# A change to a kernel

A Trainium2 kernel in raw Bass. Each change is traced through the code before it is run; then its result is given, and at the end why.

## The inputs

From the reference program:

~~~python
kernel_name = 'mk_xattn_ffn_d1_seqx_r8_6e47cb'
~~~

The reference program's inputs, by name, type and shape:

~~~text
x: float32 [4, 256, 128]
ctx_1024: float32 [4, 512, 128]
L0_xattn_cos: float32 [512, 32]
L0_xattn_sin: float32 [512, 32]
L0_xattn_ln_lat_g: float32 [128]
L0_xattn_ln_lat_b: float32 [128]
L0_xattn_ln_ctx_g: float32 [128]
L0_xattn_ln_ctx_b: float32 [128]
L0_xattn_Wq: float32 [128, 1024]
L0_xattn_Wkv: float32 [128, 2048]
L0_xattn_Wo: float32 [1024, 128]
L0_xattn_bo: float32 [128]
L0_ffn_gamma1: float32 [128]
L0_ffn_Wq: float32 [128, 128]
L0_ffn_bq: float32 [128]
L0_ffn_Wdown: float32 [128, 64]
L0_ffn_bdown: float32 [64]
L0_ffn_Wup: float32 [64, 256]
L0_ffn_bup: float32 [256]
L0_ffn_Wo: float32 [128, 128]
L0_ffn_bo: float32 [128]
L0_ffn_gamma2: float32 [128]
L0_ffn_Wg: float32 [128, 8]
L0_ffn_bg: float32 [8]
L0_ffn_We: float32 [8, 128, 128]
~~~

## The kernel

This version passes the check below. Parts that the changes do not touch are left out, as marked.

~~~python
import concourse.bass as bass
from concourse import mybir
from contextlib import ExitStack
fp32 = mybir.dt.float32
fp32r = mybir.dt.float32r
ALU = mybir.AluOpType
ACT = mybir.ActivationFunctionType
AX = mybir.AxisListType.X
NB = 4
NT = 256
NS = 512
D = 128
H = 16
DH = 64
HALF = DH // 2
INNER = H * DH
PAIRS = H // 2
NPAIR = NB * PAIRS
TT = NT // 128
SC = NS // 128
LN_EPS = 1e-5
RMS_EPS = 1e-6
SCALE = DH ** -0.5
EXP_LOW = 1.6701700790245659e-05
EXP_HIGH = 59874.141715197818
G = 16
GD = D // G
L = 64
NE = 8
SCALE2 = GD ** -0.5
KV_AHEAD = 2
LAST_SLOT = NPAIR + 2 * PAIRS
POST_STEPS = {
    (0, "c"): "norm0", (1, "a"): "norm1", (1, "b"): "norm2", (1, "c"): "norm3", (2, "a"): "out_proj",
    (2, "c"): "h_T", (3, "a"): "query_down", (3, "c"): "keyval2", (8, "a"): "o_T", (8, "b"): "out_proj2",
    (10, "b"): "h2_T", (11, "b"): "gate", (12, "a"): "moe0", (12, "c"): "moe1", (13, "a"): "moe2", (13, "c"): "moe3",
}
PREP_STEPS = {(4, "b"): "ctx_T", (5, "b"): "lat_T"}
FIRST_STEPS = [("ctx_T", 0), ("cos_T", 0), ("sin_T", 0), ("lat_T", 0)]
def side_step(slot, pos):
    for b in range(NB):
        name = POST_STEPS.get((slot - PAIRS * (b + 1), pos))
        if name:
            return name, b
        name = PREP_STEPS.get((slot - PAIRS * (b - 1), pos)) if b else None
        if name:
            return name, b
    return None
TAIL_BANKS = {
    ("moe1", NB - 2): 1, ("moe3", NB - 2): 1,
    ("norm0", NB - 1): 1, ("norm1", NB - 1): 2, ("norm2", NB - 1): 3, ("norm3", NB - 1): 4, ("out_proj", NB - 1): 5,
    ("h_T", NB - 1): 2, ("query_down", NB - 1): 3, ("keyval2", NB - 1): 4, ("o_T", NB - 1): 2,
    ("out_proj2", NB - 1): 3, ("h2_T", NB - 1): 4, ("gate", NB - 1): 5,
    ("moe0", NB - 1): 0, ("moe1", NB - 1): 1, ("moe2", NB - 1): 2, ("moe3", NB - 1): 3,
}
SIDE_BANKS = 6
def side_order():
    steps = list(FIRST_STEPS)
    for slot in range(-KV_AHEAD, LAST_SLOT):
        for pos in "abc":
            if side_step(slot, pos):
                steps.append(side_step(slot, pos))
    order, used = {}, [0] * SIDE_BANKS
    for step in steps:
        k = TAIL_BANKS.get(step, 0)
        order[step] = (k, used[k])
        used[k] += 1
    return order
SIDE = side_order()
def value_units(slot):
    b, p = divmod(slot, PAIRS)
    if p >= PAIRS - 2 and b + 1 < NB:
        first = 8 * (b + 1) + 2 * (p - (PAIRS - 2))
        return [first, first + 1]
    if 1 <= p <= 4 and 0 <= b < NB:
        return [8 * b + 3 + p]
    return []
def value_units_before(slot):
    return sum(len(value_units(s)) for s in range(-KV_AHEAD, slot))
def xattn_ffn(nc, x, ctx, cos, sin, ln_lat_g, ln_lat_b, ln_ctx_g, ln_ctx_b, Wq, Wkv, Wo, bo,
              gamma1, f_Wq, f_bq, f_Wdown, f_bdown, f_Wup, f_bup, f_Wo, f_bo, gamma2, f_Wg, f_bg, f_We, out):
    es = ExitStack()
    with es:
        def sb(name, shape, dt=fp32):
            return es.enter_context(nc.sbuf_tensor(name, shape, dt))
        def pb(name):
            return es.enter_context(nc.psum_tensor(name, [128, 512], fp32))
        def sem(name):
            return es.enter_context(nc.semaphore(name))
        x_in = sb("x_in", [128, NB * TT, D])
        ctx_in = sb("ctx_in", [128, 2, SC, D])
        cos_in = sb("cos_in", [128, SC, HALF])
# ... lines 93 to 169 left out
        gden = sb("gden", [128, TT])
        gate = sb("gate", [128, TT, NE])
        half_p = sb("half_p", [128, SC])
        sc_bank = [pb(f"sc{i}") for i in range(2)]
# ... lines 174 to 178 left out
        ld = {n: sem(f"ld_{n}") for n in ("wk", "trig", "x", "wv", "wq", "bias", "wo", "ffn")}
        ld_ctx = [sem(f"ld_ctx{b}") for b in range(NB)]
        ld_vec = [sem(f"ld_vec{i}") for i in range(6)]
        s_const = sem("s_const")
# ... lines 183 to 247 left out
        def f(ap):
            return ap.bitcast(fp32)
        block = es.enter_context(nc.Block())
        def made(name, b):
            k, n = SIDE[name, b]
            return s_side[k], n + 1
        def taken(name, b):
            k, n = SIDE[name, b]
            return s_side_free[k], n + 1
        @block.sync
        def _(sp):
# ... lines 259 to 261 left out
            def load_ctx(b):
                if b >= 2:
                    sp.wait_ge(s_ctxn, b - 1)
                sp.dma_start(ctx_in[:, b % 2, :, :], ctx_v[:, SC * b:SC * b + SC, :]).then_inc(ld_ctx[b], 16)
# ... lines 266 to 278 left out
            for dst, row in ((bo_r, bo), (fbo_r, f_bo), (fbq_r, f_bq), (fbup_r, f_bup), (fbg_r, f_bg)):
                sp.dma_start(dst[:, :], row.rearrange("(a n) -> a n", a=1).to_broadcast([128, row.shape[0]]))\
                    .then_inc(ld["bias"], 16)
            for b in range(2, NB):
                load_ctx(b)
            for b in range(NB):
                if b < NB - 1:
                    sp.wait_ge(s_y, TT * (b + 1))
                else:
                    sp.wait_ge(s_mix, TT * NE)
                sp.dma_start(out_v[b], x_in[:, TT * b:TT * b + TT, :]).then_inc(s_out, 16)
            sp.wait_ge(s_out, 16 * NB)
        @block.tensor
        def _(pe):
            def split3(out_ap, w_hi, w_lo, m_hi, m_lo):
                nc.tensor.matmul(out_ap, w_hi, m_hi, start=True, stop=False)
                nc.tensor.matmul(out_ap, w_hi, m_lo, start=False, stop=False)
                return nc.tensor.matmul(out_ap, w_lo, m_hi, start=False, stop=True)
# ... lines 297 to 310 left out
            def queries(j):
                b, p = divmod(j, PAIRS)
                if p == 0:
                    pe.wait_ge(s_latT, b + 1)
                if j == 0:
                    pe.wait_ge(s_wq, 2)
                if j:
                    pe.wait_ge(s_qlo, j)
                for h in range(2):
                    w = wqD[:, :, 2 * p + h, :, :].rearrange("k s t d -> k s (t d)")
                    last = split3(pj_q[:, h * NT:(h + 1) * NT], w[:, 0, :], w[:, 1, :], latT[:, 0, :], latT[:, 1, :])
                last.then_inc(s_qproj, 1)
            def values(n, slot):
                b, unit = divmod(n, 8)
                half, c = divmod(unit, SC)
                if n == 0:
                    pe.wait_ge(s_wv, 1)
                if n >= 2:
                    pe.wait_ge(s_v, n - 1)
                pe.wait_ge(s_kmul, 2 * min(slot + KV_AHEAD + 1, NPAIR))
                rows = slice(128 * c, 128 * c + 128)
                cols = slice(512 * half, 512 * half + 512)
                split3(pj_k[n % 2][:, :], ctxT[:, 0, rows], ctxT[:, 1, rows], wvS[:, 0, cols], wvS[:, 1, cols])\
                    .then_inc(s_vproj, 1)
# ... lines 335 to 348 left out
            def times_values(j):
                b, p = divmod(j, PAIRS)
                pe.wait_ge(s_clip, 2 * j + 2)
                pe.wait_ge(s_v, 8 * b + (4 if p < PAIRS // 2 else 8))
                if j:
                    pe.wait_ge(s_u, j)
                for c in range(SC):
                    for h in range(2):
                        col = 128 * p + DH * h
                        last = nc.tensor.matmul(pv_bank[DH * h:DH * h + DH, 0:NT], v[:, c, col:col + DH],
                                                e[:, (2 * j + h) % 4, c, :], start=(c == 0), stop=(c == SC - 1))
                last.then_inc(s_pv, 1)
            def sums(j):
# ... lines 362 to 365 left out
                else:
                    pe.wait_ge(s_clip, 2 * j + 2)
                    source, chunks = e, SC
                if p == 1 and b:
                    pe.wait_ge(s_rec, b)
                if j == 1:
                    pe.wait_ge(s_const, 2)
                w = sum_rows[:, 24 - 8 * (p // 2):56 - 8 * (p // 2)]
                for c in range(chunks):
                    for g in range(4):
                        last = nc.tensor.matmul(sum_bank[32 * g:32 * g + 32, 0:NT], w,
                                                source[:, (2 * (j - 1) + g) % 4, c, :],
                                                start=(p == 1 and c == 0), stop=(p == PAIRS - 1 and c == chunks - 1))
                last.then_inc(s_sum, 1)
            def transposes(side, tiles):
                for t, tile in enumerate(tiles):
                    last = nc.tensor.transpose(side[:, 128 * t:128 * t + 128], tile, ident[:, :])
                return last
            def side_product(name, b):
                k, n = SIDE[name, b]
                side = side_banks[k]
                source = {"out_proj": "norm3", "query_down": "h_T", "keyval2": "query_down", "out_proj2": "o_T",
                          "gate": "h2_T"}.get(name)
                if source:
                    pe.wait_ge(*taken(source, b))
# ... lines 391 to 396 left out
                elif k >= 4:
                    pe.wait_ge(s_kmul, 2 * NPAIR)
                    pe.wait_ge(s_v, 8 * NB)
                if name == "ctx_T":
                    if b == 0:
# ... lines 402 to 411 left out
                elif name.startswith("norm"):
                    if name == "norm0":
                        pe.wait_ge(s_recS, b + 1)
                    if name == "norm0" and b == 0:
                        pe.wait_ge(s_spread, 1)
                    for i in range(2):
# ... lines 418 to 420 left out
                        last = nc.tensor.matmul(dst, spread[:, p, :], recS[:, 1, :], start=False, stop=True)
                elif name == "out_proj":
                    if b == 0:
                        pe.wait_ge(ld["wo"], 16)
                    for t in range(TT):
                        for p in range(PAIRS):
                            last = nc.tensor.matmul(side[:, t * D:(t + 1) * D], on[:, p, 128 * t:128 * t + 128],
                                                    wo[:, p, :], start=(p == 0), stop=(p == PAIRS - 1))
                elif name == "h_T":
                    pe.wait_ge(s_hn, b + 1)
                    last = transposes(side, [hn[:, t, :] for t in range(TT)])
                elif name == "query_down":
                    if b == 0:
                        pe.wait_ge(ld["ffn"], 16 * 6)
# ... lines 435 to 437 left out
                    last = nc.tensor.matmul(side[0:L, NT:2 * NT], fwdown[:, :], hT[:, :], start=True, stop=True)
                elif name == "keyval2":
                    for t in range(TT):
                        last = nc.tensor.matmul(side[:, 2 * D * t:2 * D * (t + 1)], dT[:, 128 * t:128 * t + 128],
                                                fwup[:, :], start=True, stop=True)
                elif name == "o_T":
                    pe.wait_ge(s_o2, b + 1)
                    last = transposes(side, [o2[:, t, :] for t in range(TT)])
                elif name == "out_proj2":
                    for t in range(TT):
                        last = nc.tensor.matmul(side[:, t * D:(t + 1) * D], oT[:, 128 * t:128 * t + 128], fwo[:, :],
                                                start=True, stop=True)
                elif name == "h2_T":
                    pe.wait_ge(s_hn2, b + 1)
                    last = transposes(side, [hn2[:, t, :] for t in range(TT)])
                elif name == "gate":
                    for t in range(TT):
                        last = nc.tensor.matmul(side[:, t * NE:(t + 1) * NE], h2T[:, 128 * t:128 * t + 128], fwg[:, :],
# ... lines 456 to 461 left out
            def side_at(slot, pos):
                step = side_step(slot, pos)
                if step:
                    side_product(*step)
            for name, b in FIRST_STEPS:
                side_product(name, b)
            for slot in range(-KV_AHEAD, LAST_SLOT):
                if slot + KV_AHEAD < NPAIR:
                    keys(slot + KV_AHEAD)
                if 0 <= slot < NPAIR:
                    scores(slot, 0)
                if 2 <= slot <= NPAIR and slot % 2 == 0:
                    sums(slot - 1)
                side_at(slot, "a")
# ... lines 476 to 486 left out
        def _(act):
            def own(ins):
                own.n += 1
                ins.then_inc(own_act, 1)
                act.wait_ge(own_act, own.n)
# ... lines 492 to 495 left out
            def key_hi(j):
                act.wait_ge(s_krot, j + 1)
                if j >= 3:
                    act.wait_ge(s_score, 4 * (j - 3) + 4)
                for h in range(2):
                    rows = slice(DH * h, DH * h + DH)
                    nc.scalar.activation(ks[rows, j % 3, h, :], krot[rows, j % 2, :], ACT.Copy).then_inc(s_khi, 1)
            def query_hi(j):
                act.wait_ge(s_qproj, j + 1)
                if j >= 2:
                    act.wait_ge(s_score, 4 * (j - 2) + 4)
                nc.scalar.activation(qs[:, j % 2, 0, :, :].rearrange("p h n -> p (h n)"), pj_q[:, :], ACT.Copy)\
                    .then_inc(s_qhi, 1)
            def value_copy(n):
                b, unit = divmod(n, 8)
                half, c = divmod(unit, SC)
                act.wait_ge(s_vproj, n + 1)
                if b:
                    act.wait_ge(s_pv, PAIRS * (b - 1) + (PAIRS // 2 if half == 0 else PAIRS))
                nc.scalar.activation(v[:, c, 512 * half:512 * half + 512], pj_k[n % 2][:, :], ACT.Copy).then_inc(s_v, 1)
            def exps(j, h):
                for half in range(2):
                    n = 4 * j + 2 * h + half
                    act.wait_ge(s_score, n + 1)
                    if j >= 2 and h == 0 and half == 0:
                        act.wait_ge(s_pv, j - 1)
                        act.wait_ge(s_esum, 2 * (j - 1))
                    nc.scalar.activation(e[:, (2 * j + h) % 4, 2 * half:2 * half + 2, :].rearrange("p c n -> p (c n)"),
                                         sc_bank[n % 2][:, :], ACT.Exp, scale=SCALE).then_inc(s_exp, 1)
            def attention_copy(j):
                act.wait_ge(s_pv, j + 1)
                if j >= PAIRS:
                    act.wait_ge(*taken(f"norm{j % PAIRS // 2}", j // PAIRS - 1))
                nc.scalar.activation(u[:, j % PAIRS, :], pv_bank[:, 0:NT], ACT.Copy).then_inc(s_u, 1)
            def side_taken(slot, pos):
                step = side_step(slot, pos)
                if step:
                    take(*step)
            def take(name, b):
                k = SIDE[name, b][0]
                side, free = side_banks[k], s_side_free[k]
                if name == "ctx_T":
                    act.wait_ge(*made(name, b))
                    if b == 0:
                        act.wait_ge(ld_vec[0], 16)
                        act.wait_ge(ld_vec[1], 16)
                    else:
                        act.wait_ge(s_ctxT, b)
                    nc.scalar.activation(ctxT_f[:, :], side[:, :], ACT.Identity, scale=CTX_G, bias=CTX_B)\
                        .then_inc(free, 1)
                elif name in ("cos_T", "sin_T"):
                    act.wait_ge(*made(name, b))
                    dst = cosT if name == "cos_T" else sinT
                    nc.scalar.activation(dst[:, :], side[:, :], ACT.Copy).then_inc(free, 1)
                elif name == "lat_T":
                    act.wait_ge(*made(name, b))
                    if b == 0:
                        act.wait_ge(ld_vec[2], 16)
                        act.wait_ge(ld_vec[3], 16)
                    else:
                        act.wait_ge(s_latT, b)
                    nc.scalar.activation(latT_f[:, :], side[:, 0:NT], ACT.Identity, scale=LAT_G, bias=LAT_B)\
                        .then_inc(free, 1)
                elif name == "h_T":
                    if b == 0:
                        act.wait_ge(ld_vec[4], 16)
                    act.wait_ge(*made(name, b))
                    nc.scalar.activation(hT[:, :], side[:, 0:NT], ACT.Copy, scale=GAM1).then_inc(free, 1)
                elif name == "query_down":
                    if b == 0:
                        act.wait_ge(ld["bias"], 16 * 6)
                    act.wait_ge(s_q2, b + 1)
                    nc.scalar.activation(dT[:, :], side[0:L, NT:2 * NT], ACT.Identity, bias=bdown_c[:, :])\
                        .then_inc(free, 1)
                elif name == "o_T":
                    act.wait_ge(*made(name, b))
                    nc.scalar.activation(oT[:, :], side[:, 0:NT], ACT.Copy).then_inc(free, 1)
                elif name == "h2_T":
                    if b == 0:
                        act.wait_ge(ld_vec[5], 16)
                    act.wait_ge(*made(name, b))
                    nc.scalar.activation(h2T[:, :], side[:, 0:NT], ACT.Copy, scale=GAM2).then_inc(free, 1)
                elif name.startswith("moe") and b < NB - 1:
                    t, half = divmod(int(name[3]), 2)
                    if name == "moe0":
                        act.wait_ge(s_gate, b + 1)
                    if half == 0 and b:
                        act.wait_ge(s_y, TT * (b - 1) + t + 1)
                    act.wait_ge(*made(name, b))
                    for i in range(4):
                        last = nc.scalar.activation(moe[:, t, 4 * half + i, :], side[:, D * i:D * i + D], ACT.Copy,
                                                    scale=gate[:, t, 4 * half + i:4 * half + i + 1])
                        last.then_inc(free if i == 3 else s_moe, 1)
            act.wait_ge(ld["wk"], 16)
            nc.scalar.activation(wkA[:, 0, :], wk_in, ACT.Copy).then_inc(s_wkhi, 1)
            for name, b in FIRST_STEPS[:3]:
                take(name, b)
            act.wait_ge(ld["wq"], 16)
            wq_twice = wq_in.rearrange("k (h d) -> k h d", h=H)
            for t in range(2):
                nc.scalar.activation(wqD[:, 0, :, t, :], wq_twice, ACT.Copy).then_inc(s_wqhi, 1)
            take(*FIRST_STEPS[3])
            act.wait_ge(ld["wv"], 16)
            nc.scalar.activation(wvS[:, 0, :], wv_in, ACT.Copy).then_inc(s_wvhi, 1)
            def second_layer(slot):
                for b in range(NB):
                    r = slot - PAIRS * (b + 1)
                    if r in (5, 6):
                        t = r - 5
                        act.wait_ge(s_attm, TT * b + t + 1)
                        a = att[:, t, :, :].rearrange("p h g -> p (h g)")
                        nc.scalar.activation(a, a, ACT.Exp, scale=SCALE2).then_inc(s_atte, 1)
            def gate_exps(slot):
                for b in range(NB):
                    if slot - PAIRS * (b + 1) == 11:
                        act.wait_ge(s_glm, b + 1)
                        a = gl[:, :, :].rearrange("p t n -> p (t n)")
                        nc.scalar.activation(a, a, ACT.Exp).then_inc(s_gle, 1)
            for slot in range(-KV_AHEAD, LAST_SLOT):
                if 0 <= slot < NPAIR:
                    exps(slot, 0)
                side_taken(slot, "a")
                second_layer(slot)
                if 0 <= slot + 1 < NPAIR:
                    query_hi(slot + 1)
                if 0 <= slot < NPAIR:
                    exps(slot, 1)
                for n in value_units(slot):
                    value_copy(n)
                if slot + KV_AHEAD < NPAIR:
                    key_hi(slot + KV_AHEAD)
                side_taken(slot, "b")
                if 1 <= slot <= NPAIR:
                    attention_copy(slot - 1)
                side_taken(slot, "c")
                gate_exps(slot)
        def products(engine, t, hh):
            q_v = q2[:, t, :].rearrange("p (h d) -> p h d", h=G)[:, 8 * hh:8 * hh + 8, :]
            k_v = kv2[:, t, :].rearrange("p (g c) -> p g c", g=G)[:, :, 0:GD]
            return engine.tensor_tensor(
                prod[:, t, 1024 * hh:1024 * hh + 1024].rearrange("p (h g d) -> p h g d", h=G // 2, g=G),
                q_v.unsqueeze(2).to_broadcast([128, G // 2, G, GD]),
                k_v.unsqueeze(1).to_broadcast([128, G // 2, G, GD]), ALU.mult)
        def weighted_values(engine, t, hh):
            v_v = kv2[:, t, :].rearrange("p (g c) -> p c g", g=G)[:, GD:2 * GD, :]
            return engine.tensor_tensor(
                prod[:, t, 1024 * hh:1024 * hh + 1024].rearrange("p (h d g) -> p h d g", h=G // 2, d=GD),
                att[:, t, 8 * hh:8 * hh + 8, :].unsqueeze(2).to_broadcast([128, G // 2, GD, G]),
                v_v.unsqueeze(1).to_broadcast([128, G // 2, GD, G]), ALU.mult)
        @block.vector
        def _(dve):
            def own(ins):
                own.n += 1
                ins.then_inc(own_dve, 1)
                dve.wait_ge(own_dve, own.n)
            own.n = 0
            def split_lo(dst, whole, hi):
                return nc.vector.tensor_tensor(dst, whole, f(hi), ALU.subtract)
            def statistics(mv, stat, tiles):
                for t, tile in enumerate(tiles):
                    last = nc.vector.bn_stats(stat[:, t, :], tile)
                own(last)
                for t in range(len(tiles)):
                    last = nc.vector.bn_aggr(mv[:, t, :], stat[:, t, :])
                return last
            def normalise(dst, src, mv, rstd, n):
                for t in range(n):
                    last = nc.vector.tensor_scalar(dst[:, t, :], src[:, t, :], mv[:, t, 0:1], rstd[:, t:t + 1],
                                                   ALU.subtract, ALU.mult)
                return last
            def ctx_statistics(b):
                dve.wait_ge(ld_ctx[b], 16)
                statistics(c_mv, c_stat, [ctx_in[:, b % 2, c, :] for c in range(SC)]).then_inc(s_cstat, 1)
            def ctx_normalise(b):
                dve.wait_ge(s_crstd, b + 1)
                if b:
                    dve.wait_ge(*made("ctx_T", b - 1))
                normalise(ctx_n, ctx_in[:, b % 2, :, :], c_mv, c_rstd, SC).then_inc(s_ctxn, 1)
            def tokens_statistics(b):
                if b == 0:
                    dve.wait_ge(ld["x"], 16)
                statistics(l_mv, l_stat, [x_in[:, TT * b + t, :] for t in range(TT)]).then_inc(s_lstat, 1)
            def tokens_normalise(b):
                dve.wait_ge(s_lrstd, b + 1)
                if b:
                    dve.wait_ge(*made("lat_T", b - 1))
                normalise(lat_2, x_in[:, TT * b:TT * b + TT, :], l_mv, l2_rstd, TT).then_inc(s_latn, 1)
            def split_ctxT(b):
                dve.wait_ge(*taken("ctx_T", b))
                if b:
                    dve.wait_ge(s_kproj, 2 * PAIRS * b)
                    dve.wait_ge(s_vproj, 8 * b)
                own(nc.vector.tensor_copy(ctxT[:, 0, :], ctxT_f[:, :]))
                split_lo(ctxT[:, 1, :], ctxT_f[:, :], ctxT[:, 0, :]).then_inc(s_ctxT, 1)
            def split_latT(b):
                dve.wait_ge(*taken("lat_T", b))
                if b:
                    dve.wait_ge(s_qproj, PAIRS * b)
                own(nc.vector.tensor_copy(latT[:, 0, :], latT_f[:, :]))
                split_lo(latT[:, 1, :], latT_f[:, :], latT[:, 0, :]).then_inc(s_latT, 1)
            def key_products(j):
                if j == 0:
                    dve.wait_ge(*taken("sin_T", 0))
                if j >= 2:
                    dve.wait_ge(s_krot, j - 1)
                for i, (dst, bank, trig) in enumerate(((kcos, pj_k[0], cosT), (ksin, pj_k[1], sinT))):
                    dve.wait_ge(s_kproj, 2 * j + i + 1)
                    nc.vector.tensor_tensor(dst[:, j % 2, :], bank[:, :], trig[:, :], ALU.mult).then_inc(s_kmul, 1)
            def key_lo(j):
                for h in range(2):
                    dve.wait_ge(s_khi, 2 * j + h + 1)
                    own_rows = slice(DH * h, DH * h + DH)
                    other = slice(DH * (1 - h), DH * (1 - h) + DH)
                    split_lo(ks[other, j % 3, h, :], krot[own_rows, j % 2, :], ks[own_rows, j % 3, h, :])\
                        .then_inc(s_klo, 1)
            def query_lo(j):
                dve.wait_ge(s_qhi, j + 1)
                split_lo(qs[:, j % 2, 1, :, :].rearrange("p h n -> p (h n)"), pj_q[:, :],
                         qs[:, j % 2, 0, :, :].rearrange("p h n -> p (h n)")).then_inc(s_qlo, 1)
            def clip(j, h):
                dve.wait_ge(s_exp, 4 * j + 2 * h + 2)
                a = e[:, (2 * j + h) % 4, :, :].rearrange("p c n -> p (c n)")
                nc.vector.tensor_scalar(a, a, EXP_LOW, EXP_HIGH, ALU.max, ALU.min).then_inc(s_clip, 1)
            def reciprocals(b):
                dve.wait_ge(s_sum, PAIRS // 2 * (b + 1))
                nc.vector.reciprocal(rec[:, :], sum_bank[:, 0:NT]).then_inc(s_rec, 1)
                dve.wait_ge(s_rec, b + 1)
                own(nc.vector.tensor_copy(recS[:, 0, :], rec[:, :]))
                split_lo(recS[:, 1, :], rec[:, :], recS[:, 0, :]).then_inc(s_recS, 1)
            def tokens(b):
                return x_in[:, TT * b:TT * b + TT, :]
            def side_taken(slot, pos):
                step = side_step(slot, pos)
                if step:
                    take(*step)
            def flat(ap):
                return ap.rearrange("p t n -> p (t n)")
            def twice(row):
                return row[:, :].unsqueeze(1).to_broadcast([128, TT, row.shape[1]])
            def square_sums(ss, src):
                for t in range(TT):
                    last = nc.vector.tensor_tensor_reduce(out=hn2[:, t, :], in0=src[:, t, :], in1=src[:, t, :], scale=1.0,
                                                          scalar=0.0, op0=ALU.mult, op1=ALU.add,
                                                          accum_out=ss[:, t:t + 1])
                return last
            def take(name, b):
                k = SIDE[name, b][0]
                side, free = side_banks[k], s_side_free[k]
                if name.startswith("norm"):
                    i = int(name[4])
                    dve.wait_ge(s_u, PAIRS * b + 2 * i + 2)
                    if i == 0 and b:
                        dve.wait_ge(*made("out_proj", b - 1))
                    if i == 0 and b >= 2:
                        dve.wait_ge(s_y, TT * (b - 1))
                    dve.wait_ge(*made(name, b))
                    nc.vector.tensor_tensor(flat(on[:, 2 * i:2 * i + 2, :]), flat(u[:, 2 * i:2 * i + 2, :]),
                                            side[:, :], ALU.mult).then_inc(free, 1)
                elif name == "out_proj":
                    dve.wait_ge(s_xb, b + 1)
                    dve.wait_ge(*made(name, b))
                    nc.vector.tensor_tensor(flat(tokens(b)), side[:, 0:NT], flat(tokens(b)), ALU.add)\
                        .then_inc(free, 1)
                elif name == "query_down":
                    if b == 0:
                        dve.wait_ge(ld["bias"], 16 * 6)
                    if b:
                        dve.wait_ge(s_prod, b)
                    dve.wait_ge(*made(name, b))
                    nc.vector.tensor_tensor(q2[:, :, :], side[:, 0:NT].rearrange("p (t n) -> p t n", t=TT),
                                            twice(fbq_r), ALU.add).then_inc(s_q2, 1)
                elif name == "keyval2":
                    if b:
                        dve.wait_ge(s_prod2, b)
                    dve.wait_ge(*made(name, b))
                    nc.vector.tensor_tensor(kv2[:, :, :], side[:, :].rearrange("p (t n) -> p t n", t=TT),
                                            twice(fbup_r), ALU.add).then_inc(free, 1)
                    dve.wait_ge(*taken(name, b))
                elif name == "out_proj2":
                    dve.wait_ge(s_xlb, b + 1)
                    dve.wait_ge(*made(name, b))
                    nc.vector.tensor_tensor(flat(xl[:, b % 2, :, :]), side[:, 0:NT], flat(xl[:, b % 2, :, :]), ALU.add)\
                        .then_inc(free, 1)
                    dve.wait_ge(*taken(name, b))
                    square_sums(ss2, xl[:, b % 2, :, :]).then_inc(s_ss2, 1)
                elif name == "gate":
                    dve.wait_ge(*made(name, b))
                    nc.vector.tensor_tensor(gl[:, :, :], side[:, 0:TT * NE].rearrange("p (t n) -> p t n", t=TT),
                                            twice(fbg_r), ALU.add).then_inc(free, 1)
                    dve.wait_ge(*taken(name, b))
                    own(nc.vector.tensor_reduce(gmax[:, :], gl[:, :, :], AX, ALU.max))
                    nc.vector.tensor_tensor(gl[:, :, :], gl[:, :, :],
                                            gmax[:, :].unsqueeze(2).to_broadcast([128, TT, NE]),
                                            ALU.subtract).then_inc(s_glm, 1)
            def gates(b):
                dve.wait_ge(s_gle, b + 1)
                own(nc.vector.tensor_reduce(gden[:, :], gl[:, :, :], AX, ALU.add))
                own(nc.vector.reciprocal(gden[:, :], gden[:, :]))
                nc.vector.tensor_tensor(gate[:, :, :], gl[:, :, :], gden[:, :].unsqueeze(2).to_broadcast([128, TT, NE]),
                                        ALU.mult).then_inc(s_gate, 1)
            def reduce_logits(b, t):
                for hh in range(2):
                    pr = prod[:, t, 1024 * hh:1024 * hh + 1024].rearrange("p (h g d) -> p h g d", h=G // 2, g=G)
                    last = nc.vector.tensor_reduce(att[:, t, 8 * hh:8 * hh + 8, :], pr, AX, ALU.add)
                own(last)
                own(nc.vector.tensor_reduce(amax[:, t, :], att[:, t, :, :], AX, ALU.max))
                nc.vector.tensor_tensor(att[:, t, :, :], att[:, t, :, :],
                                        amax[:, t, :].unsqueeze(2).to_broadcast([128, G, G]),
                                        ALU.subtract).then_inc(s_attm, 1)
            def weight_sums(b, t):
                dve.wait_ge(s_atte, TT * b + t + 1)
                own(nc.vector.tensor_reduce(aden[:, t, :], att[:, t, :, :], AX, ALU.add))
                own(nc.vector.reciprocal(aden[:, t, :], aden[:, t, :]))
            def reduce_outputs(b, t):
                o_t = o2[:, t, :].rearrange("p (h d) -> p h d", h=G)
                for hh in range(2):
                    pr = prod[:, t, 1024 * hh:1024 * hh + 1024].rearrange("p (h d g) -> p h d g", h=G // 2, d=GD)
                    last = nc.vector.tensor_reduce(o_t[:, 8 * hh:8 * hh + 8, :], pr, AX, ALU.add)
                own(last)
                return nc.vector.tensor_tensor(o_t, o_t, aden[:, t, :].unsqueeze(2).to_broadcast([128, G, GD]),
                                               ALU.mult)
            def layer_norm_statistics(b):
                dve.wait_ge(*taken("out_proj", b))
                statistics(f_mv, f_stat, [tokens(b)[:, t, :] for t in range(TT)]).then_inc(s_fstat, 1)
            def layer_norm(b):
                dve.wait_ge(s_frstd, b + 1)
                normalise(hn, tokens(b), f_mv, rr1, TT).then_inc(s_hn, 1)
                if b >= 2:
                    dve.wait_ge(s_x23, b - 1)
                normalise(xl[:, b % 2, :, :], tokens(b), f_mv, f_rstd, TT).then_inc(s_xl, 1)
            def root_norm(b):
                dve.wait_ge(s_rr2, b + 1)
                for t in range(TT):
                    last = nc.vector.tensor_scalar(hn2[:, t, :], xl[:, b % 2, t, :], rr2[:, t:t + 1], None, ALU.mult)
                last.then_inc(s_hn2, 1)
            def mix_experts(b):
                dve.wait_ge(s_x23, b + 1)
                dve.wait_ge(s_gate, b + 1)
                for i in range(NE):
                    for t in range(TT):
                        if i % 4 == 0:
                            dve.wait_ge(*made(f"moe{2 * t + i // 4}", b))
                        if i:
                            dve.wait_ge(s_mix, TT * (i - 1) + t + 1)
                        side = side_banks[SIDE[f"moe{2 * t + i // 4}", b][0]]
                        row = x_in[:, TT * b + t, :]
                        nc.vector.scalar_tensor_tensor(row, side[:, D * (i % 4):D * (i % 4) + D],
                                                       gate[:, t, i:i + 1], row, ALU.mult, ALU.add).then_inc(s_mix, 1)
            def second_layer(slot, when):
                for b in range(NB):
                    r = slot - PAIRS * (b + 1)
                    if (r, when) == (0, "late"):
                        reciprocals(b)
                    if (r, when) == (2, "early"):
                        layer_norm_statistics(b)
                    if (r, when) == (2, "late"):
                        layer_norm(b)
                    if (r, when) == (3, "end"):
                        for hh in range(2):
                            last = products(nc.vector, 0, hh)
                        own(last)
                    if (r, when) == (4, "late"):
                        reduce_logits(b, 0)
                    if (r, when) == (5, "late"):
                        dve.wait_ge(s_prod, b + 1)
                        reduce_logits(b, 1)
                        weight_sums(b, 0)
                        for hh in range(2):
                            last = weighted_values(nc.vector, 0, hh)
                        own(last)
                    if (r, when) == (6, "late"):
                        weight_sums(b, 1)
                        reduce_outputs(b, 0)
                    if (r, when) == (7, "late"):
                        dve.wait_ge(s_prod2, b + 1)
                        reduce_outputs(b, 1).then_inc(s_o2, 1)
                    if (r, when) == (10, "first"):
                        root_norm(b)
                    if (r, when) == (12, "first"):
                        gates(b)
                    if (r, when) == (13, "late") and b == NB - 1:
                        mix_experts(b)
            ctx_statistics(0)
            dve.wait_ge(ld["trig"], 32)
            for r in range(4):
                nc.vector.tensor_copy(trig4[:, 0, :, r, :], cos_in[:, :, :]).then_inc(s_trig, 1)
            for r in range(4):
                nc.vector.tensor_scalar(trig4[:, 1, :, r, :], sin_in[:, :, :], -1.0 if r % 2 == 0 else 1.0,
                                        None, ALU.mult).then_inc(s_trig, 1)
            ctx_normalise(0)
            tokens_statistics(0)
            dve.wait_ge(s_wkhi, 1)
            own(split_lo(wkA[:, 1, :], wk_in, wkA[:, 0, :]))
            split_ctxT(0)
            for s in range(2):
                src = f(wkA[:, s, :]).rearrange("k (h t i) -> k h t i", t=2, i=HALF)
                dst = wkB[:, s, :].rearrange("k (h t i) -> k h t i", t=2, i=HALF)
                for t in range(2):
                    last = nc.vector.tensor_copy(dst[:, :, t, :], src[:, :, 1 - t, :])
            last.then_inc(s_wk, 1)
            tokens_normalise(0)
            dve.wait_ge(s_wqhi, 2)
            wq_v = wq_in.rearrange("k (h d) -> k h d", h=H)
            split_lo(wqD[:, 1, :, 0, :], wq_v, wqD[:, 0, :, 0, :]).then_inc(s_wq, 1)
            split_latT(0)
            for slot in range(-KV_AHEAD, LAST_SLOT):
                b, p = divmod(slot, PAIRS)
                more = 0 <= b < NB - 1
                if slot + KV_AHEAD < NPAIR:
                    key_products(slot + KV_AHEAD)
                if more and p == 5:
                    split_ctxT(b + 1)
                second_layer(slot, "first")
                if slot == 0:
                    dve.wait_ge(s_const, 3)
                    nc.vector.tensor_copy(spread[:, :, :], spread_f[:, :, :]).then_inc(s_spread, 1)
                if 0 <= slot < NPAIR:
                    clip(slot, 0)
                side_taken(slot, "a")
                second_layer(slot, "early")
                if 0 <= slot + 1 < NPAIR:
                    query_lo(slot + 1)
                if more and p == 6:
                    split_latT(b + 1)
                if 0 <= slot + 1 < NPAIR:
                    key_lo(slot + 1)
                second_layer(slot, "mid")
                if 0 <= slot < NPAIR:
                    clip(slot, 1)
                second_layer(slot, "late")
                side_taken(slot, "b")
                if more:
                    if p == 1:
                        ctx_statistics(b + 1)
                        tokens_statistics(b + 1)
                    if p == 2:
                        ctx_normalise(b + 1)
                        tokens_normalise(b + 1)
                side_taken(slot, "c")
                second_layer(slot, "end")
        @block.gpsimd
        def _(pool):
            def own(ins):
                own.n += 1
                ins.then_inc(own_pool, 1)
                pool.wait_ge(own_pool, own.n)
            own.n = 0
            def inverse_root(dst, var, eps):
                own(nc.gpsimd.tensor_scalar_add(dst, var, eps))
                return nc.gpsimd.tensor_tensor(dst, dst, half_p[:, 0:dst.shape[1]], ALU.pow)
            def ctx_rstd(b):
                pool.wait_ge(s_cstat, b + 1)
                inverse_root(c_rstd[:, :], c_mv[:, :, 1], LN_EPS).then_inc(s_crstd, 1)
            def two_norms(rstd, both, mv, eps):
                own(inverse_root(rstd[:, :], mv[:, :, 1], LN_EPS))
                own(nc.gpsimd.tensor_tensor(both[:, :], rstd[:, :], rstd[:, :], ALU.mult))
                own(nc.gpsimd.tensor_tensor(both[:, :], both[:, :], mv[:, :, 1], ALU.mult))
                own(inverse_root(both[:, :], both[:, :], eps))
                return nc.gpsimd.tensor_tensor(both[:, :], both[:, :], rstd[:, :], ALU.mult)
            def tokens_rstd(b):
                pool.wait_ge(s_lstat, b + 1)
                two_norms(l_rstd, l2_rstd, l_mv, LN_EPS).then_inc(s_lrstd, 1)
            def mean_square_root(dst, ss):
                own(nc.gpsimd.tensor_scalar(dst[:, :], ss[:, :], 1.0 / D, RMS_EPS, ALU.mult, ALU.add))
                return nc.gpsimd.tensor_tensor(dst[:, :], dst[:, :], half_p[:, 0:TT], ALU.pow)
            nc.gpsimd.memset(half_p[:, :], -0.5)
            own(nc.gpsimd.memset(ident[:, :], 0.0))
            nc.gpsimd.affine_select(out=ident[:, :], in_=ident[:, :], compare_op=ALU.not_equal, fill=1.0, base=0,
                                    pattern=[[-1, 128]], channel_multiplier=1).then_inc(s_const, 1)
            ctx_rstd(0)
            tokens_rstd(0)
            pool.wait_ge(s_wqhi, 2)
            nc.gpsimd.tensor_tensor(wqD[:, 1, :, 1, :], wq_in.rearrange("k (h d) -> k h d", h=H), f(wqD[:, 0, :, 1, :]),
                                    ALU.subtract).then_inc(s_wq, 1)
            pool.wait_ge(s_wvhi, 1)
            nc.gpsimd.tensor_tensor(wvS[:, 1, :], wv_in, f(wvS[:, 0, :]), ALU.subtract).then_inc(s_wv, 1)
            own(nc.gpsimd.memset(sum_rows[:, :], 0.0))
            nc.gpsimd.memset(sum_rows[:, 24:32], 1.0).then_inc(s_const, 1)
            own(nc.gpsimd.memset(spread_f[:, :, :], 0.0))
            sp_v = spread_f[:, :, :].rearrange("k (i q) (h c) -> k i q h c", q=2, h=2)
            nc.gpsimd.affine_select(out=sp_v, in_=sp_v, compare_op=ALU.not_equal, fill=1.0, base=0,
                                    pattern=[[-8, PAIRS // 2], [-64, 2], [-32, 2], [0, DH]], channel_multiplier=1)\
                .then_inc(s_const, 1)
            def rotate(j):
                pool.wait_ge(s_kmul, 2 * j + 2)
                if j >= 2:
                    pool.wait_ge(s_klo, 2 * (j - 1))
                nc.gpsimd.tensor_tensor(krot[:, j % 2, :], kcos[:, j % 2, :], ksin[:, j % 2, :], ALU.add)\
                    .then_inc(s_krot, 1)
            def chunk_sums(j, h):
                n = 2 * j + h
                pool.wait_ge(s_clip, n + 1)
                if j >= 2 and h == 0:
                    pool.wait_ge(s_sum, j // 2)
                nc.gpsimd.tensor_tensor(esum[:, n % 4, :, :], e[:, n % 4, 0:2, :], e[:, n % 4, 2:4, :], ALU.add)\
                    .then_inc(s_esum, 1)
            def sum_experts(b, t):
                pool.wait_ge(*taken(f"moe{2 * t + 1}", b))
                pool.wait_ge(s_moe, 6 * (TT * b + t + 1))
                n = NE
                while n > 1:
                    n //= 2
                    own(nc.gpsimd.tensor_tensor(moe[:, t, 0:n, :], moe[:, t, 0:n, :], moe[:, t, n:2 * n, :], ALU.add))
                nc.gpsimd.tensor_tensor(x_in[:, TT * b + t, :], x_in[:, TT * b + t, :], moe[:, t, 0, :], ALU.add)\
                    .then_inc(s_y, 1)
            def second_layer(slot, part):
                for b in range(NB):
                    r = slot - PAIRS * (b + 1)
                    if (r, part) == (1, 0):
                        if b == 0:
                            pool.wait_ge(ld["bias"], 16 * 6)
                        pool.wait_ge(s_latn, b + 1)
                        tokens = x_in[:, TT * b:TT * b + TT, :]
                        nc.gpsimd.tensor_tensor(tokens, tokens, bo_r[:, :].unsqueeze(1).to_broadcast([128, TT, D]),
                                                ALU.add).then_inc(s_xb, 1)
                    if (r, part) == (2, 0):
                        pool.wait_ge(s_fstat, b + 1)
                        two_norms(f_rstd, rr1, f_mv, RMS_EPS).then_inc(s_frstd, 1)
                    if (r, part) == (3, 0):
                        pool.wait_ge(s_xl, b + 1)
                        nc.gpsimd.tensor_tensor(xl[:, b % 2, :, :], xl[:, b % 2, :, :],
                                                fbo_r[:, :].unsqueeze(1).to_broadcast([128, TT, D]), ALU.add)\
                            .then_inc(s_xlb, 1)
                    if r == 4:
                        if part == 0:
                            pool.wait_ge(*taken("keyval2", b))
                        last = products(nc.gpsimd, 1, part)
                        if part == 1:
                            last.then_inc(s_prod, 1)
                    if (r, part) in ((6, 1), (7, 0)):
                        if r == 6:
                            pool.wait_ge(s_atte, TT * b + 2)
                        last = weighted_values(nc.gpsimd, 1, r - 6)
                        if r == 7:
                            last.then_inc(s_prod2, 1)
                    if (r, part) == (9, 0):
                        pool.wait_ge(s_ss2, b + 1)
                        mean_square_root(rr2, ss2).then_inc(s_rr2, 1)
                        tokens = x_in[:, TT * b:TT * b + TT, :]
                        nc.gpsimd.tensor_tensor(tokens, tokens, xl[:, b % 2, :, :], ALU.add).then_inc(s_x23, 1)
                    if (r, part) in ((13, 1), (16, 0)) and b < NB - 1:
                        if r == 13:
                            pool.wait_ge(s_x23, b + 1)
                        sum_experts(b, part ^ 1)
            for slot in range(-KV_AHEAD, LAST_SLOT):
                b, p = divmod(slot, PAIRS)
                if slot + KV_AHEAD < NPAIR:
                    rotate(slot + KV_AHEAD)
                if 0 <= slot < NPAIR - 2:
                    chunk_sums(slot, 0)
                second_layer(slot, 0)
                if 0 <= slot < NPAIR - 2:
                    chunk_sums(slot, 1)
                second_layer(slot, 1)
                if 0 <= b < NB - 1:
                    if p == 1:
                        ctx_rstd(b + 1)
                        tokens_rstd(b + 1)
_INS = ['x', 'ctx_1024', 'L0_xattn_cos', 'L0_xattn_sin', 'L0_xattn_ln_lat_g', 'L0_xattn_ln_lat_b',
        'L0_xattn_ln_ctx_g', 'L0_xattn_ln_ctx_b', 'L0_xattn_Wq', 'L0_xattn_Wkv', 'L0_xattn_Wo', 'L0_xattn_bo',
        'L0_ffn_gamma1', 'L0_ffn_Wq', 'L0_ffn_bq', 'L0_ffn_Wdown', 'L0_ffn_bdown', 'L0_ffn_Wup', 'L0_ffn_bup',
        'L0_ffn_Wo', 'L0_ffn_bo', 'L0_ffn_gamma2', 'L0_ffn_Wg', 'L0_ffn_bg', 'L0_ffn_We']
_OUTS = [((4, 256, 128), 'float32')]
def kernel(**inputs):
    import numpy as _np
    import concourse.bacc as _bacc
    from concourse import mybir as _mybir
    from concourse.bass_utils import run_bass_kernel_spmd as _run
    nc = _bacc.Bacc("TRN2", target_bir_lowering=False, num_devices=1)
    arrays, args = {}, []
    for name in _INS:
        a = _np.ascontiguousarray(inputs[name])
        arrays[f"in_{name}_dram"] = a
        args.append(nc.dram_tensor(f"in_{name}_dram", a.shape, _mybir.dt.from_np(a.dtype), kind="ExternalInput").ap())
    for i, (shape, dtype) in enumerate(_OUTS):
        dt = _mybir.dt.from_np(_np.dtype(dtype))
        args.append(nc.dram_tensor(f"out_{i}_dram", shape, dt, kind="ExternalOutput").ap())
    xattn_ffn(nc, *args)
    r = _run(nc, [arrays], core_ids=[0])
    got = tuple(r.results[0][f"out_{i}_dram"] for i in range(len(_OUTS)))
    return got[0]
~~~

## The check

Each version is built for the chip and then run in the instruction-level simulator with its race detector on. The run must end, and the outputs must be finite and agree with the reference within bounds. A version can fail by a data race, a semaphore race, a deadlock, NaN or inf, wrong values, a read of memory that it has not written, or a refusal by the build. The simulator fills memory that was never written with NaN and refuses most reads of bytes that still belong to an earlier tile.

## Change 1, to the kernel above

~~~diff
--- before.py
+++ after.py
@@ -31,9 +31,9 @@
 KV_AHEAD = 2
 LAST_SLOT = NPAIR + 2 * PAIRS
 POST_STEPS = {
-    (0, "c"): "norm0", (1, "a"): "norm1", (1, "b"): "norm2", (1, "c"): "norm3", (2, "a"): "out_proj",
-    (2, "c"): "h_T", (3, "a"): "query_down", (3, "c"): "keyval2", (8, "a"): "o_T", (8, "b"): "out_proj2",
-    (10, "b"): "h2_T", (11, "b"): "gate", (12, "a"): "moe0", (12, "c"): "moe1", (13, "a"): "moe2", (13, "c"): "moe3",
+    (1, "a"): "norm0", (1, "b"): "norm1", (1, "c"): "norm2", (2, "a"): "norm3", (2, "b"): "out_proj",
+    (3, "b"): "h_T", (3, "c"): "query_down", (4, "a"): "keyval2", (8, "a"): "o_T", (8, "b"): "out_proj2",
+    (10, "c"): "h2_T", (11, "a"): "gate", (12, "c"): "moe0", (13, "a"): "moe1", (13, "c"): "moe2", (14, "a"): "moe3",
 }
 PREP_STEPS = {(4, "b"): "ctx_T", (5, "b"): "lat_T"}
 FIRST_STEPS = [("ctx_T", 0), ("cos_T", 0), ("sin_T", 0), ("lat_T", 0)]
@@ -615,13 +615,13 @@
                 if 0 <= slot < NPAIR:
                     exps(slot, 0)
                 side_taken(slot, "a")
-                second_layer(slot)
                 if 0 <= slot + 1 < NPAIR:
                     query_hi(slot + 1)
                 if 0 <= slot < NPAIR:
                     exps(slot, 1)
                 for n in value_units(slot):
                     value_copy(n)
+                second_layer(slot)
                 if slot + KV_AHEAD < NPAIR:
                     key_hi(slot + KV_AHEAD)
                 side_taken(slot, "b")
@@ -726,7 +726,7 @@
                 return x_in[:, TT * b:TT * b + TT, :]
             def side_taken(slot, pos):
                 step = side_step(slot, pos)
-                if step:
+                if step and step[0] != "out_proj":
                     take(*step)
             def flat(ap):
                 return ap.rearrange("p t n -> p (t n)")
@@ -846,11 +846,11 @@
                     r = slot - PAIRS * (b + 1)
                     if (r, when) == (0, "late"):
                         reciprocals(b)
-                    if (r, when) == (2, "early"):
+                    if (r, when) == (2, "end"):
                         layer_norm_statistics(b)
-                    if (r, when) == (2, "late"):
+                    if (r, when) == (3, "first"):
                         layer_norm(b)
-                    if (r, when) == (3, "end"):
+                    if (r, when) == (4, "early"):
                         for hh in range(2):
                             last = products(nc.vector, 0, hh)
                         own(last)
@@ -931,6 +931,8 @@
                     if p == 2:
                         ctx_normalise(b + 1)
                         tokens_normalise(b + 1)
+                if p == 2 and 1 <= b <= NB:
+                    take("out_proj", b - 1)
                 side_taken(slot, "c")
                 second_layer(slot, "end")
         @block.gpsimd
@@ -1008,19 +1010,19 @@
                         tokens = x_in[:, TT * b:TT * b + TT, :]
                         nc.gpsimd.tensor_tensor(tokens, tokens, bo_r[:, :].unsqueeze(1).to_broadcast([128, TT, D]),
                                                 ALU.add).then_inc(s_xb, 1)
-                    if (r, part) == (2, 0):
+                    if (r, part) == (3, 0):
                         pool.wait_ge(s_fstat, b + 1)
                         two_norms(f_rstd, rr1, f_mv, RMS_EPS).then_inc(s_frstd, 1)
-                    if (r, part) == (3, 0):
+                    if (r, part) == (3, 1):
                         pool.wait_ge(s_xl, b + 1)
                         nc.gpsimd.tensor_tensor(xl[:, b % 2, :, :], xl[:, b % 2, :, :],
                                                 fbo_r[:, :].unsqueeze(1).to_broadcast([128, TT, D]), ALU.add)\
                             .then_inc(s_xlb, 1)
-                    if r == 4:
-                        if part == 0:
+                    if (r, part) in ((4, 1), (5, 0)):
+                        if r == 4:
                             pool.wait_ge(*taken("keyval2", b))
-                        last = products(nc.gpsimd, 1, part)
-                        if part == 1:
+                        last = products(nc.gpsimd, 1, r - 4)
+                        if r == 5:
                             last.then_inc(s_prod, 1)
                     if (r, part) in ((6, 1), (7, 0)):
                         if r == 6:
~~~

### Trace

1. The diff, hunk by hunk.
 - `POST_STEPS`: new (slot, position) for fourteen of the sixteen side products. This touches `SIDE`, and so the side banks and `s_side` / `s_side_free` counts.
 - ACT loop: `second_layer(slot)` (exp on `att`, `s_atte`) moves from before `query_hi` to after the `value_copy` calls.
 - DVE `side_taken`: skips `out_proj`.
 - DVE `second_layer`: `layer_norm_statistics` goes from (2, early) to (2, end), `layer_norm` from (2, late) to (3, "first"), and `products(…, 0, hh)` from (3, end) to (4, early).
 - DVE loop: `take("out_proj", b - 1)` is added at `p == 2`.
 - Pool `second_layer`: `two_norms` goes from (2,0) to (3,0), the `fbo_r` add from (3,0) to (3,1), and products from (4,0),(4,1) to (4,1),(5,0).

2. Do two side steps now claim one position? Post slots taken mod 8 give 1a, 1b, 1c, 2a, 2b, 3b, 3c, 4a, 0a, 0b, 2c, 3a, 4c, 5a, 5c, 6a. The prep steps hold 4b and 5b. All are distinct, so `side_step` drops nothing. The last is moe3 for b=3 at slot 32+14=46, below `LAST_SLOT` = 48.

3. Do the tail banks keep a sensible order? On bank 1, norm0 of b=3 is at 33a, moe1 of b=2 at 37a, moe3 of b=2 at 38a, and moe1 of b=3 at 45a. `side_order` recomputes the counts from the same loop, so `made` and `taken` agree with issue order. The waits that `side_product` makes before reusing a bank are partly left out. The printed `elif k >= 4` waits hold for norm3 at 34a and out_proj at 34b.

4. Does the ACT move starve DVE? `second_layer` acts at r=5 and r=6. At r=5 it needs `s_attm` = 2b+1, given by `reduce_logits(b, 0)` at (4, late). At r=6 it needs 2b+2, given at (5, late). DVE waits for `s_atte` in `weight_sums` at (5, late) and (6, late), after `clip(slot, 1)`, which already needs `exps(slot, 1)`.
 The new predecessors are the value copies. Slot 13 (p=5) has none. Slot 14 (p=6) has units 16 and 17, whose `values` wait on `s_kmul` ≥ 2·17, incremented by `key_products(16)` at the head of DVE's slot 14, before any `s_atte` wait. Their `s_pv` need is 8+4, already produced by earlier pairs. No cycle appears in the printed lines.

5. Is the removed `out_proj` take fully replaced? At slot 10, b=1 and p=2, so `take("out_proj", 0)` runs. At slot 34, b=4, so `take("out_proj", 3)` runs, and `1 <= b <= NB` admits it. Slots 18 and 26 give batches 1 and 2. It precedes `side_taken(slot, "c")`. The `ctx_normalise` and `tokens_normalise` in front of it wait on Pool work from p==1. `layer_norm_statistics` at (2, end) then waits `taken("out_proj", b)`. This hunk closes.

6. Now the moved layer norm. DVE at r=3, b=0 is slot 11. DVE's order in a slot is:
 - `key_products(slot + KV_AHEAD)`
 - `second_layer(slot, "first")`
 - `clip(slot, 0)`
 - then the rest.

 `layer_norm(0)` begins with `dve.wait_ge(s_frstd, b + 1)`, that is `s_frstd` ≥ 1. Who increments it? Only Pool's `two_norms(f_rstd, rr1, f_mv, RMS_EPS).then_inc(s_frstd, 1)`, now at (3, 0), which is slot 11 part 0.

7. Pool's order in slot 11 is:
 - `rotate(13)`
 - `chunk_sums(11, 0)`
 - `second_layer(11, 0)`
 - `chunk_sums(11, 1)`
 - `second_layer(11, 1)`.

 `rotate(13)` needs `s_kmul` ≥ 28, given by `key_products(13)`, which precedes the layer norm on DVE. It also needs `s_klo` ≥ 24, given by `key_lo(11)` in DVE's slot 10. So Pool passes it.
 `chunk_sums(11, 0)` has n = 22 and runs `pool.wait_ge(s_clip, n + 1)`, that is `s_clip` ≥ 23. Its guard `0 <= slot < NPAIR - 2` is 11 < 30, so the call is made.

8. Can `s_clip` be 23 by then? Each `clip(j, h)` adds one. Slots 0 to 10 give 22. The 23rd is `clip(11, 0)`, which DVE issues only after `second_layer(11, "first")`. DVE stands in that call, waiting for `s_frstd` ≥ 1. Pool would supply it only after passing the `s_clip` ≥ 23 wait. No other printed line increments either semaphore. The loop is closed: DVE `layer_norm(0)` → Pool `two_norms` → Pool `chunk_sums(11, 0)` → DVE `clip(11, 0)` → behind DVE `layer_norm(0)`.

9. Could either engine go past its wait? The Trainium skill's overview says each engine has its own instruction stream and program counter, and its PSUM page gives the VectorE and GpSimdE queues as strict FIFO. The explicit `wait_ge` instructions stand in each stream before the work concerned, so neither side can hoist the later `clip` or `two_norms`. A useful contrast is `root_norm` at (10, "first"): it waits `s_rr2` from Pool's (9, 0), a whole slot earlier, so a "first" wait is safe there. In the earlier placement, `layer_norm` sat at (2, "late"), after both clips of its slot, and Pool's (2, 0) needed only the first.

10. Does something fail before slot 11? In slots 9 and 10 the norm products wait on `made`, and on `s_u` ≥ 2, 4, 6, 8, reached by ACT's slot 8. `attention_copy(8)` in ACT's slot 9 waits `taken("norm0", 0)`, and DVE frees that at 9a, before it needs any later copy. `out_proj` waits `s_xb` from Pool (1, 0), slot 9. The added `take` writes `x_in` after that wait, and statistics follow `taken`. No race is seen on these accesses.

11. The remaining hunks, briefly. Pool's `fbo_r` add at (3, 1) waits `s_xl`. DVE products at (4, early) follow the keyval2 take at 4a on the same engine, which ends with `dve.wait_ge(*taken(name, b))`. Pool products at (4, 1) and (5, 0) end with `s_prod`, which DVE awaits at (5, late) after both clips of that slot, so Pool can get there. `sum_experts` at r=13 waits `taken("moe1")`, which ACT issues at 13a. Each closes, but the last ones lie beyond the point where the run stops.

12. Weighing. The cycle in steps 6 to 8 depends on no timing: it arises for batch 0 at slot 11 on every schedule, and nothing earlier in the printed lines fails. The forecast is that DVE and Pool stall for ever, ACT and PE starve after them, and no output store is reached: a deadlock.

Verdict before the run: it deadlocks (chance of passing: 2 in 100).

### Result

The version deadlocked.

~~~text
DeadlockException: Deadlock detected!
simulate(): machine quiescent with 19 timeline(s) still parked — deadlock:
  core 0 I-2605: parked on SemWait { wait: SyncWait { sync_type: semaphore, id: 135, ant_name: Some("s_side0"), wait_mode: sem_ge_imm, wait_value: Some(12), wait_reg: None }, receive_overhead_ns: 8 }
  core 0 I-3515: parked on SemWait { wait: SyncWait { sync_type: semaphore, id: 168, ant_name: Some("s_frstd"), wait_mode: sem_ge_imm, wait_value: Some(1), wait_reg: None }, receive_overhead_ns: 7 }
  core 0 I-4433: parked on SemWait { wait: SyncWait { sync_type: semaphore, id: 159, ant_name: Some("s_clip"), wait_mode: sem_ge_imm, wait_value: Some(23), wait_reg: None }, receive_overhead_ns: 8 }
[cut]
~~~

## Trying a fix

Steps 6 to 8 found this loop. I-3515 is `layer_norm(0)` waiting for `s_frstd` 1; I-4433 is `chunk_sums(11, 0)` waiting for `s_clip` 23. I-2605's `s_side0` 12 is the count of `h_T` 0, starved behind `s_hn`.

~~~diff
--- before.py
+++ after.py
@@ -849,5 +849,5 @@
                     if (r, when) == (2, "end"):
                         layer_norm_statistics(b)
-                    if (r, when) == (3, "first"):
+                    if (r, when) == (3, "early"):
                         layer_norm(b)
                     if (r, when) == (4, "early"):
~~~

At "early", `clip(11, 0)` has already raised `s_clip` to 23, so Pool reaches `two_norms` and DVE gets `s_frstd`. `h_T` at 3b and Pool's `fbo_r` add at (3, 1) still come later. At slot 19 the older batch's `gate` take now precedes the norm; PE issues that gate at 11a, before `h_T`. Left-out PE waits and later moved steps remain the risk, but the printed order shows no second loop. Chance of passing: 88 in 100.

The patched version passed the check.

The run confirms that `layer_norm` at "early" breaks the loop; the patched version was not run on a chip. This cures the fault and adds no wait. It gives up one part of the change: the norm no longer precedes `clip(slot, 0)` and the position "a" take on DVE. The code shows another place: Pool's `two_norms` in front of `chunk_sums(slot, 0)`.

## Why change 1 failed

The rule comes from the code: two in-order streams each wait on what the other issues later. Before the change, `layer_norm` stood at (2, "late"), behind both clips of its slot, so Pool could always reach `two_norms`. A chip would be harmed too: no timing satisfies the waits (not run), and the Trainium skill's hang-debugging page lists unsatisfiable waits as a hang cause.

The trace in hindsight. The forecast was right, by the true cause, and steps 6 to 8 decided it. Step 10 is also borne out: the norms, `out_proj` and `h_T` are uses 7 to 12 of bank 0, so the run reached slot 11 before it stopped. Step 3 rested partly on left-out `side_product` waits, as it said. Step 4 names only the value copies as new predecessors of ACT's `second_layer`, but `query_hi(slot + 1)` and `exps(slot, 1)` now stand in front of it too; DVE waits for both, in `query_lo` and `clip(slot, 1)`, before `weight_sums`, so its conclusion is not changed. The deadlock by itself settles nothing about the hunks in steps 4, 5 and 11 for later slots; the patched version keeps those lines and passed the simulator, though no run tested one of them alone. The trace named no second fault, and none showed.

To carry over. When a consumer or its producer is moved within an in-order stream, list what the producer's engine waits for before producing, and check that none of those waits depends, directly or through other engines, on an instruction that stands behind the consumer's wait.
